# A change to a kernel

A Trainium2 kernel in raw Bass. Each change is traced through the code before it is run; then its result is given, and at the end why.

## The kernel

This version passes the check below. Parts that the changes do not touch are left out, as marked.

~~~python
from contextlib import ExitStack
import numpy as np
import concourse.bass as bass
from concourse import mybir
F32, BF16, I32 = mybir.dt.float32, mybir.dt.bfloat16, mybir.dt.int32
ACT = mybir.ActivationFunctionType
ALU = mybir.AluOpType
AX = mybir.AxisListType
P = 128
B, S, D = 8, 256, 256
NT = B * S // P
H, DH = 16, 16
HU = 8
# ... lines 14 to 42 left out
        if self.reg is None and self.c in SPLIT_AT:
# ... lines 44 to 46 left out
def wait(e, sem, value):
    if not isinstance(value, int):
        e.wait_ge(sem, value)
        if e.engine in TICKS:
            e.sem_inc(TICKS[e.engine], 1)
    elif value > 0:
        e.wait_ge(sem, value)
LOOP_FROM, LOOPS = 3, 2
GROUPS = ((0, 2), (2, 4), (4, 8), (8, 12), (12, 16))
# ... lines 56 to 70 left out
def attention(nc, top, a, K):
    x_sb, ctx_sb, gates, identf = K["x"], K["ctx"], K["gates"], K["identf"]
    rows_ln, route = K["ln_b"], K["route"]
    x, ctx_in, g_x, g_f = a["x"], a["ctx_1024"], a["g_xattn"], a["g_ffn"]
    with ExitStack() as ctx:
        sb = lambda n, s, d: ctx.enter_context(nc.sbuf_tensor("a_" + n, s, d))
        ps = lambda n, s, d: ctx.enter_context(nc.psum_tensor(n, s, d))
        sem = top
# ... lines 79 to 89 left out
        nm = sb("nm", [P, 2, HU, 2], F32)
# ... lines 91 to 95 left out
        rz = sb("rz", [P, 2, 4], F32)
# ... lines 97 to 101 left out
        M = ps("M", [P, 512], F32)
# ... lines 103 to 107 left out
        s_st, s_rs, s_dv, s_mr = sem("s_st"), sem("s_rs"), sem("s_dv"), sem("s_mr")
# ... lines 109 to 115 left out
        s_xw, s_zr, s_nm = sem("s_xw"), sem("s_zr"), sem("s_nm")
        lin = K["lin"]
# ... lines 118 to 120 left out
        logits = M[:, 0:NT * E0].rearrange("p (t e) -> p t e", e=E0)
        route.place_banks(xT_turned, logits)
        def sync(e):
            def load(dst, src, i, s):
                t0, t1 = GROUPS[i]
# ... lines 126 to 189 left out
        def pool(e):
# ... lines 191 to 242 left out
            def step(n):
# ... lines 244 to 278 left out
                if n.valid():
                    r = n.mod(4)
                    wait(e, s_pv, (n - 4).times(2, 3))
                    e.tensor_copy(v32[:, r, :, :, 0:DH],
                                  ctx_sb[:, bass.ds(n.tile(), 2), P * n.mod(2):P * n.mod(2) + P].rearrange(
# ... lines 284 to 305 left out
        def scalar(e):
            def normalise(n):
                wait(e, s_tt, (n - 2).times(1, 1))
                for c in range(2):
                    t = n.tile() + c
                    e.activation(qn[:, n.mod(2), c:c + 1, :], x_sb[:, bass.ds(t, 1), P * n.mod(2):P * n.mod(2) + P],
                                 ACT.Identity, bias=nmr[:, bass.ds(t, 1)], scale=rstd[:, bass.ds(t, 1)]).then_inc(s_qn, 1)
# ... lines 313 to 403 left out
        def vector(e):
# ... lines 405 to 408 left out
            def statistics(g):
                t0, t1 = GROUPS[g]
# ... lines 411 to 424 left out
            def ones(r):
# ... lines 426 to 428 left out
            def norm(m, g):
# ... lines 430 to 439 left out
                c0 = P * m.mod(2) + 4 * DH * g
# ... lines 441 to 528 left out
        def tensor(e):
# ... lines 530 to 545 left out
            def pass1(n, h):
# ... lines 547 to 550 left out
                for c in range(2):
                    dst = S1[h % 2]
# ... lines 553 to 640 left out
class Chain:
    def __init__(self, e, sem, count=0):
        self.e, self.sem, self.count = e, sem, count
    def __call__(self, ins):
        ins.then_inc(self.sem, 1)
        self.count += 1
        self.e.wait_ge(self.sem, self.count)
# ... lines 648 to 650 left out
E1 = 8
# ... lines 652 to 665 left out
    def __init__(self, sem, name, x_sb, tmp, eps=1e-5):
        self.stats, self.mv, self.vare, self.mhalf, self.rstd, self.nmr = tmp
        self.x, self.eps = x_sb, eps
        self.s_st, self.s_mv, self.s_var, self.s_rs, self.s_nm = (
            sem(name + n) for n in ("_stats", "_mv", "_var", "_rstd", "_nmr"))
# ... lines 671 to 690 left out
class Router:
    def __init__(self, sb, K):
        self.K = K
# ... lines 694 to 701 left out
        self.xT = flat[:, 1, :].rearrange("p (u a b t) -> p u a b t", a=2, b=2, t=P)
    def place_banks(self, T, logits):
        self.T, self.logits = T, logits
# ... lines 705 to 708 left out
    def normalise(self, e, first, end):
        e.wait_ge(self.norm.s_nm, 1 + max(g for g, (t0, _) in enumerate(NORM_GROUPS) if t0 <= first))
        for t in range(first, end):
            e.tensor_scalar(self.xn[:, t, :], self.K["x"][:, t, :], self.norm.rstd[:, t:t + 1], self.norm.nmr[:, t:t + 1],
                            ALU.mult, ALU.add).then_inc(self.s_ln, 1)
    def normalise_scalar(self, e, first, end):
        e.wait_ge(self.norm.s_nm, 1 + max(g for g, (t0, _) in enumerate(NORM_GROUPS) if t0 <= first))
        for t in range(first, end):
            e.activation(self.xn[:, t, :], self.K["x"][:, t, :], ACT.Identity, bias=self.norm.nmr[:, t:t + 1],
                         scale=self.norm.rstd[:, t:t + 1]).then_inc(self.s_la, 1)
# ... lines 719 to 752 left out
    c(e.tensor_reduce(mx, lg, axis=AX.X, op=ALU.max))
# ... lines 754 to 757 left out
def keep_clock(e, bank, K, n):
    for _ in range(n):
        e.matmul(bank, K["onesb"][:], K["onesb"][:, 0:1].to_broadcast([P, bank.shape[1]]), start=True, stop=True)
# ... lines 761 to 769 left out
    def __init__(self, sync, tensor, scalar, vector, pool, stored, gates=None, late=None):
        self.sync, self.tensor, self.scalar, self.vector, self.pool = sync, tensor, scalar, vector, pool
        self.stored, self.gates, self.late = stored, gates, late
def tile_banks(nc, ctx, pre):
    ps = lambda n, s: ctx.enter_context(nc.psum_tensor(pre + n, s, F32))
    HP, T = [ps(f"HP{i}", [P, NJ, P]) for i in range(2)], [ps(f"T{i}", [P, 512]) for i in range(2)]
    return HP, [ps(f"Y{i}", [P, 512]) for i in (1, 0)][::-1], T
def expert_tiles(nc, sem, pre, K, tiles, rows_dram, y_dram, table, func, cols, load, load_small, side, head, banks):
    w1, w2, s_w1, s_w2, ready = K["w1"], K["w2"], K["s_w1"], K["s_w2"], K["w_ready"]
    WR = len(s_w1)
    GR, YR = 8, 4
    AHEAD = GR - 2
    with ExitStack() as ctx:
        sb = lambda n, s, d: ctx.enter_context(nc.sbuf_tensor(pre + n, s, d))
# ... lines 784 to 789 left out
        HP, Y, T = banks
        states = [t[:] for t in T] + [HP[i // 2][:, i % 2 * 4:i % 2 * 4 + 4, :].rearrange("p a b -> p (a b)") for i in range(4)]
        turned, product = [t[:, 0:D] for t in T], [HP[1][:, 4 * i:4 * i + 4, :].rearrange("p a b -> p (a b)") for i in range(2)]
        s_rw = [sem(f"{pre}rw{i}") for i in range(GR)]
# ... lines 794 to 799 left out
        with nc.Block(no_gpsimd_drain=True) as block:
            @block.sync
            def _(e):
# ... lines 803 to 817 left out
                e.wait_ge(s_rw[1], 16)
                head.late(e)
                for n in range(tiles):
                    weights(n + (WR - 1), False)
# ... lines 822 to 827 stand in the diff
                side.load_rows(e)
            @block.tensor
            def _(e):
                def turn_rows(n):
                    wait(e, s_rw[n % GR], landed(n, GR))
                    wait(e, s_te, n - 1)
                    for k in range(2):
                        i = e.transpose(T[n % 2][:, P * k:P * k + P], rows[:, n % GR, P * k:P * k + P], K["identf"][:])
# ... lines 836 to 858 left out
                side.tensor_head(e, turned, product, Y[1][:, 0:D])
                turn_rows(0)
                for n in range(tiles + 1):
                    if n < tiles:
                        up(n)
                    if n == 0:
                        side.tensor_free(e, NT)
                    if n + 1 < tiles:
                        turn_rows(n + 1)
                    if n == 2:
# ... lines 869 to 875 stand in the diff
            def _(e):
                head.scalar(e)
                side.scalar_head(e, turned, product)
                for n in range(tiles):
# ... lines 880 to 882 left out
                    for j in range(NJ):
                        if j % 4 == 0:
                            wait(e, s_hp, 2 * n + j // 4 + 1)
                        i = e.activation(hT[:, r, j, :], HP[r][:, j, :], func, bias=col[:, n % 4, j:j + 1])
                        if j % 4 == 3:
# ... lines 888 to 893 stand in the diff
                    r = n % 2
                    wait(e, s_t, n + 1)
# ... lines 896 to 904 left out
                side.vector_head(e)
                evac(0)
                side.complete(e, 0)
                for n in range(tiles + 1):
                    if n + 1 < tiles:
                        evac(n + 1)
                    side.vector(e, n, Y[1][:, 0:D])
# ... lines 912 to 917 stand in the diff
                    r = n % GR
                    wait(e, s_t, n - GR + 1)
                    e.indirect_dma_start(rows[:, r], None, rows_dram, bass.IndirectOffsetOnAxis(ap=table[:, n, 0:1], axis=0),
                                         bounds_check=TOK - 1, oob_is_err=False).then_inc(s_rw[r], 16)
# ... lines 922 to 929 left out
                for n in range(tiles + 1):
                    if n + AHEAD < tiles:
                        fetch(n + AHEAD)
# ... lines 933 to 938 stand in the diff
    return n + sum(mixed_tile(m) is not None for m in range(n))
def last_entry(n):
    return entry_of(n) + (mixed_tile(n) is not None)
def top2_tiles(nc, sem, K, table, table2, cols, load, load_small, load_lane, load_lane_small, out, s_gt, head, banks):
# ... lines 943 to 945 left out
    GR, YR = 8, 4
    AHEAD = GR - 2
    with ExitStack() as ctx:
        sb = lambda n, s: ctx.enter_context(nc.sbuf_tensor("e1_" + n, s, F32))
# ... lines 950 to 957 left out
        HP, Y, T = banks
        flatHP = [v[:].rearrange("p j t -> p (j t)") for v in HP]
        s_rw = [sem(f"e1_rw{i}") for i in range(GR)]
# ... lines 961 to 982 left out
        with nc.Block(no_gpsimd_drain=True) as block:
# ... lines 984 to 1139 left out
            def _(e):
# ... lines 1141 to 1159 left out
                def add_biases(n):
# ... lines 1161 to 1164 left out
                    for b in range(2):
                        half = slice(512 * b, 512 * b + 512)
# ... lines 1167 to 1232 left out
    for dst, pattern, base, mul in ((place, [[1, P]], 0, 0), (part, [[0, NT]], 0, 1), (ttile, [[1, NT]], k * NT, 0)):
# ... lines 1234 to 1280 left out
def switch_layer(nc, sem, a, K, before):
    gates, route = K["gates"], K["route"]
    with ExitStack() as ctx:
        sb = lambda n, s, d: ctx.enter_context(nc.sbuf_tensor("b_" + n, s, d))
# ... lines 1285 to 1288 left out
        lin = K["lin"]
        lin.place(ctx, nc)
        with ExitStack() as c2:
            sb2 = lambda n, s, d: c2.enter_context(nc.sbuf_tensor("b_" + n, s, d))
            lg, w, ex = (sb2(n, [P, NT, E0], F32) for n in ("lg", "w", "ex"))
# ... lines 1294 to 1300 left out
            t1 = sb2("t1", [P, 8, NT], F32)
# ... lines 1302 to 1307 left out
            s_cn, s_ex, s_r2, s_io, s_tab, s_oh = (sem("b_" + n) for n in ("cn", "ex", "r2", "io", "tab", "oh"))
# ... lines 1309 to 1425 left out
            def load_small(e, n, col, s_col, b2, s_b2):
                e.dma_start(col, b1T[:, bass.ds(n.times(NJ), NJ)]).then_inc(s_col, 16)
                e.dma_start(b2, a["L0_ffn_b2"][bass.ds(n.times(1), 1), :].to_broadcast([P, D])).then_inc(s_b2, 16)
            expert_tiles(nc, sem, "e0_", K, E0, K["rows"], K["y0"], table, ACT.Relu, NJ, load, load_small, lin,
                         Head(route_sync, route_tensor, route_scalar, route_vector, route_pool, stored, late=late), banks)
def load_w0(e, a, n, second, dst, s):
    if second:
        src = a["L0_ffn_W2"].rearrange("e (j p) d -> p (e j) d", p=P)[:, bass.ds(n.times(NJ), NJ), :]
    else:
        src = a["L0_ffn_W1"].rearrange("e (k p) f -> p (e k) f", p=P)[:, bass.ds(n.times(2), 2), :]
    e.dma_start(dst, src).then_inc(s, 16)
# ... lines 1437 to 1439 left out
class KeysValues:
    def __init__(self, a, sb, sem, K, rows):
# ... lines 1442 to 1451 stand in the diff
        self.s_wkv, self.s_w, self.n_w = sem("c_wkv"), sem("c_w"), 16 * 8
        self.s_y0 = [sem(f"c_y0{i}") for i in range(len(Y0_GROUPS))]
# ... lines 1454 to 1468 left out
    def load_rows(self, e):
        for (t0, t1), s in zip(Y0_GROUPS, self.s_y0):
            e.dma_start(self.y0[:, t0:t1, :], self.K["y0"].rearrange("(t p) d -> p t d", p=P)[:, t0:t1, :]).then_inc(s, 16)
    def load_kv(self, e):
        half = lambda n: self.a["L1_xattn_" + n].rearrange("(k p) n -> p k n", p=P)
        e.dma_start(self.wkv[:, :, 0:D], half("wk")).then_inc(self.s_wkv, 16)
        e.dma_start(self.wkv[:, :, D:2 * D], half("wv")).then_inc(self.s_wkv, 16)
    def load(self, e):
        a, s = self.a, self.s_w
        half = lambda n: a["L1_xattn_" + n].rearrange("(k p) n -> p k n", p=P)
        row = lambda n: a["L1_xattn_" + n].rearrange("(o n) -> o n", o=1)
        e.dma_start(self.wq[:], half("wq")).then_inc(s, 16)
        e.dma_start(self.wd[:], half("dense_w")).then_inc(s, 16)
        e.dma_start(self.gam[:], row("ln_gamma").to_broadcast([P, D])).then_inc(s, 16)
        e.dma_start(self.bet[:], row("ln_beta").to_broadcast([P, D])).then_inc(s, 16)
        e.dma_start(self.db[:], row("dense_b")).then_inc(s, 16)
# ... lines 1485 to 1494 stand in the diff
        c(e.affine_select(out=headm[:], in_=headm[:], compare_op=ALU.is_ge, fill=0.0, base=0,
                          pattern=[[-DH, HU]], channel_multiplier=1))
        c(e.affine_select(out=headm[:], in_=headm[:], compare_op=ALU.is_ge, fill=0.0, base=DH - 1,
                          pattern=[[DH, HU]], channel_multiplier=-1))
        c(e.tensor_copy(mask[:, 0:P].rearrange("p (h d) -> p h d", d=DH),
                        headm[:].unsqueeze(2).to_broadcast([P, HU, DH])))
        c(e.tensor_copy(mask[:, P:HW], headm[:]))
    def state(self, e, b, bank, s):
        for h in range(2):
            for c in range(2):
                t = 2 * b + c
                i = e.matmul(bank[:, 0:P + 1] if h == 0 else bank[:, D:D + P + 1], self.key[:, t, P * h:P * h + P],
                             self.values[:, self.slot(t), (P + 1) * h:(P + 1) * h + P + 1], start=(c == 0), stop=(c == 1))
        i.then_inc(s, 1)
    def block_diagonal(self, e, b, bank, s):
# ... lines 1510 to 1523 left out
        sb = lambda n, s: ctx.enter_context(nc.sbuf_tensor("kv_" + n, s, F32))
        self.st, self.mv, self.rs = sb("st", [P, 2, 2, 6]), sb("mv", [P, 2, 2, 2]), sb("rs", [P, 2, 2])
        self.tk = sb("tk", [P, 2, 2 * D])
        self.ones = sb("ones", [P, P])
# ... lines 1528 to 1532 left out
    def constants(self, e):
        e.memset(self.ones[:], 1.0 / D).then_inc(self.s_kg, 1)
# ... lines 1535 to 1611 left out
        for i, raw in enumerate((self.key[:, t, :], self.value(t))):
# ... lines 1613 to 1616 left out
    def complete(self, e, t):
        r = t % 2
        e.wait_ge(self.s_ks, t + 1)
        e.reciprocal(self.rs[:, r, :], self.rs[:, r, :]).then_inc(self.s_kf, 1)
        wait(e, self.s_kd, t - 1)
        for i, raw in enumerate((self.key[:, t, :], self.value(t))):
            e.scalar_tensor_tensor(self.tk[:, r, D * i:D * i + D], raw, self.mv[:, r, i, 0:1],
                                   self.gam[:], ALU.subtract, ALU.mult).then_inc(self.s_kf, 1)
        for i in range(2):
            e.wait_ge(self.s_kf, 5 * t + 2 + i)
            e.scalar_tensor_tensor(self.tk[:, r, D * i:D * i + D], self.tk[:, r, D * i:D * i + D], self.rs[:, r, i:i + 1],
                                   self.bet[:], ALU.mult, ALU.add).then_inc(self.s_kf, 1)
        e.wait_ge(self.s_kf, 5 * t + 4)
        e.tensor_scalar(self.key[:, t, :], self.tk[:, r, 0:D], 0.0, EPS_K, ALU.max, ALU.add).then_inc(self.s_kz, 1)
# ... lines 1631 to 1642 left out
    def pool(self, e, n):
# ... lines 1644 to 1649 left out
        if n < NT:
            t = n
            em = self.ccol[:, t:t + 1]
# ... lines 1653 to 1659 left out
VW = D + 2
LEAD = 2
# ... lines 1662 to 1679 stand in the diff
        rs = sb("rs", [P, 2, 1])
        qh = sb("qh", [P, 2, D])
        qT, qr = sb("qT", [P, 2, 2, P]), sb("qr", [P, 2, 2, P])
        zr = sb("zr", [P, 2, 2, HU])
        att, mixed = sb("att", [P, 4, D]), sb("mixed", [P, 4, D])
        K["lane_biases"], K["lane_hidden"] = att[:].rearrange("p n d -> p (n d)"), lin.wkv[:].rearrange("p k n -> p (k n)")
        aT = sb("aT", [P, 2, 2, P])
        dn = sb("dn", [P, 2, D])
# ... lines 1688 to 1709 stand in the diff
        (s_cst, s_gb, s_db, s_kv, s_bd, s_ad, s_tx, s_xe, s_u, s_bn, s_rc, s_ap, s_qt, s_qe, s_rl, s_at, s_z, s_an, s_ot, s_oe,
         s_dd, s_d2, s_r2, s_dn, s_gm, s_x2) = (sem("c_" + n) for n in (
             "cst", "gb", "dbt", "kv", "bd", "ad", "tx", "xe", "u", "bn", "rc", "ap", "qt", "qe", "rl", "at", "z", "an", "ot", "oe",
             "dd", "d2", "r2", "dn", "gm", "x2"))
        LAG = 8
        END = NT + LAG + 4
# ... lines 1716 to 1733 stand in the diff
                    e.dma_start(flat[b, :, P * (t % 2):P * (t % 2) + P, :].rearrange("h n d -> n h d"),
                                att[:, t % 4, :].rearrange("p (h d) -> p h d", d=DH)).then_inc(s_fl[b % 2], 16)
                e.wait_ge(s_fl[b % 2], 32 * (b // 2 + 1))
                for t in (2 * b, 2 * b + 1):
                    wait(e, s_ot, t - 3)
# ... lines 1739 to 1744 stand in the diff
            c = Chain(e, s_cst)
            c(e.memset(eps[:, 0:1], EPS_LN * 1e-5))
            c(e.memset(eps[:, 1:2], EPS_LN))
            c(e.memset(eps[:, 2:3], EPS_Z * EPS_Z))
# ... lines 1749 to 1760 stand in the diff
            def rectified(t):
                r = t % 2
                e.wait_ge(s_qe, t + 1)
                wait(e, s_at, t - 1)
                e.tensor_tensor(qr[:, r], qT[:, r], eps[:, 3:4].unsqueeze(2).to_broadcast([P, 2, P]), ALU.add).then_inc(s_rl, 1)
            def scaled(t):
                r = t % 2
                e.wait_ge(s_dn, t + 1)
                e.tensor_tensor(dn[:, r], dn[:, r], gam[:], ALU.mult).then_inc(s_gm, 1)
                e.wait_ge(s_gm, 2 * t + 1)
                e.tensor_tensor(dn[:, r], dn[:, r], bet[:], ALU.add).then_inc(s_gm, 1)
# ... lines 1772 to 1789 stand in the diff
            def key_values(b):
                wait(e, s_bd, 2 * (b - STATES_EARLY - 1))
                lin.state(e, b, banks[b % 2], s_kv)
            def turn_x(t):
                e.wait_ge(s_ad, t + 1)
                wait(e, s_xe, t)
                for k in range(2):
                    i = e.transpose(TX[:, P * k:P * k + P], x_sb[:, t, P * k:P * k + P], K["identf"][:])
                i.then_inc(s_tx, 1)
            def queries(t):
# ... lines 1800 to 1806 stand in the diff
                wait(e, s_qe, t)
                for h in range(2):
                    i = e.transpose(QT[:, P * h:P * h + P], qh[:, t % 2, P * h:P * h + P], K["identf"][:])
                i.then_inc(s_qt, 1)
# ... lines 1811 to 1864 stand in the diff
                    turn_x(i - 1)
                if 0 <= i - 4 < NT:
                    attend(i - 4)
                if 0 <= i - LAG < NT:
# ... lines 1869 to 1885 stand in the diff
                    if t == t0:
                        e.wait_ge(s, 16)
                e.activation(y0[:, t, :], y0[:, t, :], ACT.Copy, scale=K["gk0"][:, t:t + 1]).then_inc(s_yg, 1)
# ... lines 1889 to 1891 left out
            def move_x(t):
                e.wait_ge(s_tx, t + 1)
                wait(e, s_u, t - 1)
                e.activation(xT[:, t % 2].rearrange("p k t -> p (k t)"), TX[:, 0:D], ACT.Copy).then_inc(s_xe, 1)
# ... lines 1896 to 1902 stand in the diff
                for h in range(2):
                    i = e.activation(qT[:, t % 2, h, :], QT[:, P * h:P * h + P], ACT.Relu,
                                     bias=lin.ccol[:, NT + 2 + h:NT + 3 + h], scale=lin.ccol[:, NT + h:NT + h + 1])
                i.then_inc(s_qe, 1)
            def root(t):
                e.wait_ge(s_vq, t + 1)
                e.activation(rs[:, t % 2], rs[:, t % 2], ACT.Sqrt, bias=eps[:, 0:1]).then_inc(s_sq, 1)
            def root_out(t):
                e.wait_ge(s_d2, 2 * t + 2)
                e.activation(rs2[:, t % 2], mv2[:, t % 2, 1:2], ACT.Sqrt, bias=eps[:, 1:2]).then_inc(s_s2, 1)
            def move_out(t):
                e.wait_ge(s_ot, t + 1)
                wait(e, s_dd, t - 1)
                e.activation(aT[:, t % 2].rearrange("p k t -> p (k t)"), OT[:, 0:D], ACT.Copy).then_inc(s_oe, 1)
            def apply_out(t):
                e.wait_ge(s_r2, t + 1)
                wait(e, s_x2, t - 1)
                e.activation(dn[:, t % 2, :], DN[t % 2], ACT.Copy, scale=rs2[:, t % 2]).then_inc(s_dn, 1)
# ... lines 1921 to 1930 stand in the diff
                if 0 <= i - LAG - 1 < NT:
                    root_out(i - LAG - 1)
                if 0 <= i - 2 < NT:
                    root(i - 2)
                if 0 <= i - LAG < NT:
                    move_out(i - LAG)
# ... lines 1937 to 1939 left out
                    apply(i - 2)
# ... lines 1941 to 1954 stand in the diff
                lin.block_diagonal(e, b, banks[b % 2], s_bd)
            def add_expert(t):
                e.wait_ge(s_yg, t + 1)
                e.tensor_tensor(x_sb[:, t, :], x_sb[:, t, :], y0[:, t, :], ALU.add).then_inc(s_ad, 1)
            def measure_x(t):
                e.wait_ge(s_ad, t + 1)
                e.bn_stats(st[:, t % 4, 0, :], x_sb[:, t, :]).then_inc(s_bn, 1)
            def measure(t):
                r = t % 2
                e.wait_ge(s_u, t + 1)
                e.bn_stats(st[:, t % 4, 1, :], U[r]).then_inc(s_bn, 1)
# ... lines 1966 to 1971 left out
                wait(e, s_ap, t - 1)
                e.scalar_tensor_tensor(rs[:, r], mvx[:, r, 1:2], EPS_LN, mvu[:, r, 1:2], ALU.mult, ALU.add).then_inc(s_vq, 1)
            def inverse(t):
                e.wait_ge(s_sq, t + 1)
                e.reciprocal(rs[:, t % 2], rs[:, t % 2]).then_inc(s_rc, 1)
            def inverse_out(t):
                e.wait_ge(s_s2, t + 1)
                e.reciprocal(rs2[:, t % 2], rs2[:, t % 2]).then_inc(s_r2, 1)
            def divide(t):
# ... lines 1981 to 1984 left out
                e.tensor_scalar(zr[:, r], AT[:, :, P:HW], EPS_K, None, ALU.add).then_inc(s_z, 1)
# ... lines 1986 to 1988 left out
                e.tensor_tensor(att[:, t % 4, :].rearrange("p (h g d) -> p h g d", h=2, d=DH),
                                AT[:, :, 0:P].rearrange("p h (g d) -> p h g d", d=DH),
                                zr[:, r].unsqueeze(3).to_broadcast([P, 2, HU, DH]), ALU.mult).then_inc(s_an, 1)
            def measure_out(t):
                e.wait_ge(s_dd, t + 1)
                e.bn_stats(st2[:, t % 2, :], DN[t % 2]).then_inc(s_d2, 1)
                e.wait_ge(s_d2, 2 * t + 1)
                e.bn_aggr(mv2[:, t % 2, :], st2[:, t % 2, :]).then_inc(s_d2, 1)
            def measure_z(t):
                e.wait_ge(s_x2, t + 1)
# ... lines 1999 to 2015 stand in the diff
                    add_expert(i)
                if i < NT:
                    measure_x(i)
                if STATES_EARLY <= i < B:
# ... lines 2020 to 2022 left out
                if 0 <= i - LAG - 1 < NT:
# ... lines 2024 to 2041 stand in the diff
    par, lg = K["top"]["par"], K["top"]["lg"]
    with ExitStack() as ctx:
        sb = lambda n, s, d=F32: ctx.enter_context(nc.sbuf_tensor("d_" + n, s, d))
# ... lines 2045 to 2052 left out
        def entry(e, n, k, top):
            return e.value_load(etab[0:1, k, bass.ds(n.times(1), 1)], min_val=0, max_val=top)
        def load(e, n, second, dst, s, free):
# ... lines 2056 to 2061 left out
            e.dma_start(dst, src, **({} if n.reg is None and n.c < 2 else {"cond": new})).then_inc(s, 16)
# ... lines 2063 to 2066 left out
        def load_lane(e, c, l, second, dst, s):
# ... lines 2068 to 2072 left out
            e.dma_start(dst, src, cond=lane_entry(e, c, l, 1, 1)).then_inc(s, 16)
        def load_lane_small(e, c, l, col, s_col, b1, s_b1, b2, s_b2):
            x = lane_entry(e, c, l, 0, E1 - 1)
            e.dma_start(col, par[:, bass.ds(x, 1), NJ:N_COL]).then_inc(s_col, 16)
            e.dma_start(b1, a["L1_ffn_b1"][bass.ds(x, 1), :].to_broadcast([LANE, FF])).then_inc(s_b1, 16)
            e.dma_start(b2, a["L1_ffn_b2"][bass.ds(x, 1), :].to_broadcast([LANE, D])).then_inc(s_b2, 16)
        def load_small(e, n, col, s_col, b2, s_b2):
            x = entry(e, n, 0, E1 - 1)
            e.dma_start(col, par[:, bass.ds(x, 1), :]).then_inc(s_col, 16)
# ... lines 2082 to 2093 left out
        with ExitStack() as c2:
            sb2 = lambda n, s, d=F32: c2.enter_context(nc.sbuf_tensor("d_" + n, s, d))
# ... lines 2096 to 2100 left out
            t1 = sb2("t1", [P, 12, NT])
# ... lines 2102 to 2127 left out
            s_cn, s_ex, s_r2, s_io = (sem("d_" + n) for n in ("cn", "ex", "r2", "io"))
# ... lines 2129 to 2299 left out
def program(nc, a, out):
    with ExitStack() as ctx:
        sb = lambda n, s, d: ctx.enter_context(nc.sbuf_tensor(n, s, d))
        sem = lambda n: ctx.enter_context(nc.semaphore(n))
        K = {"x": sb("x_sb", [P, NT + 2, D], F32), "ctx": sb("ctx_sb", [P, NT + 2, D], F32),
             "gates": sb("gates", [P, 8], F32)}
        for q in (mybir.EngineType.Pool, mybir.EngineType.SP):
            TICKS[q] = ctx.enter_context(nc.semaphore(f"tick_{len(TICKS)}"))
        K["identf"] = sb("identf", [P, P], F32)
        K["onesf"] = sb("onesf", [1, P], F32)
        K["onesb"] = sb("onesb", [P, P], BF16)
# ... lines 2311 to 2324 left out
        K["lin"] = KeysValues(a, sb, sem, K, rows)
        K["route"] = Router(sb, K)
        K["z"] = rows
        K["top"] = {"par": sb("top_par", [P, E1, N_COL], F32), "lg": sb("top_lg", [P, NT, E1], F32)}
        K["s_kept"] = sem("s_kept")
        with expert_weights(nc, sem, "w0_", K, 4):
            K["w_ready"] = 4
            K["lin"].stage()
            with Phase(nc) as phase:
# ... lines 2334 to 2336 left out
                states = ExitStack()
# ... lines 2338 to 2357 left out
~~~

## The check

Each version is built for the chip and then run in the instruction-level simulator with its race detector on. The run must end, and the outputs must be finite and agree with the reference within bounds. A version can fail by a data race, a semaphore race, a deadlock, NaN or inf, wrong values, a read of memory that it has not written, or a refusal by the build. The simulator fills memory that was never written with NaN and refuses most reads of bytes that still belong to an earlier tile.

## Change 1, to the kernel above

~~~diff
--- before.py
+++ after.py
@@ -822,6 +822,7 @@
                     weights(n + (WR - 2), True)
                     if n + 2 < tiles:
                         small(n + 2)
+                    side.load_router(e, n - 4)
                 e.wait_ge(s_h, 2 * tiles)
                 for r in range(YR):
                     e.wait_ge(s_st[r], landed(tiles - 1 - (tiles - 1 - r) % YR, YR))
@@ -869,7 +870,9 @@
                         e.wait_ge(side.s_cw, 2)
                     if n >= 1:
                         down(n - 1)
+                side.turn_router(e, states[4])
                 side.tensor_tail(e, states)
+                side.sum_router(e, states[5])
                 e.wait_ge(s_y, tiles - 1)
                 keep_clock(e, Y[0][:], K, 4)
             @block.scalar
@@ -888,6 +891,7 @@
                             i.then_inc(s_h, 1)
                     if n + LEAD < NT:
                         side.scalar(e, n + LEAD)
+                side.keep_router(e, states[4])
             @block.vector
             def _(e):
                 def evac(n):
@@ -912,6 +916,8 @@
                     if n >= 1:
                         out(n - 1)
                 side.vector_tail(e, states)
+                side.centre_router(e, states[5])
+                e.wait_ge(side.s_rz, 1)
             @block.gpsimd
             def _(e):
                 def fetch(n):
@@ -933,6 +939,7 @@
                     side.pool(e, n)
                     if n >= 1:
                         store(n - 1)
+                side.scale_router(e)
 def mixed_tile(n):
     return SEQ[n] - PAIRS if SEQ[n] >= PAIRS else None
 def entry_of(n):
@@ -1442,10 +1449,13 @@
         self.a, self.K, self.key = a, K, rows
         self.wkv = sb("c_wkv", [P, 2, 2 * D], F32)
         self.ctxT = sb("c_ctxT", [P, 2, 2, P], F32)
-        self.wq = sb("c_wq", [P, 2, D], F32)
-        self.wd = sb("c_wd", [P, 2, D], F32)
+        self.wq_all, self.wd_all = sb("c_wq", [P, 2, D + E1], F32), sb("c_wd", [P, 2, D + E1], F32)
+        self.wq, self.wd = self.wq_all[:, :, 0:D], self.wd_all[:, :, 0:D]
         self.gam, self.bet = sb("c_gam", [P, D], F32), sb("c_bet", [P, D], F32)
-        self.db = sb("c_db", [1, D], F32)
+        self.db_all = sb("c_db", [1, D + E1], F32)
+        self.db = self.db_all[:, 0:D]
+        self.s_raw, self.s_rp, self.s_rc, self.s_rw, self.s_rs, self.s_rz = (
+            sem("c_" + n) for n in ("raw", "params_turned", "params_kept", "router_scaled", "router_sums", "router_centred"))
         self.crow = sb("c_row", [ROWS, P], F32)
         self.ccol = sb("c_col", [P, ROWS], F32)
         self.values = K["ctx"][:].rearrange("p t d -> p (t d)")[:, 0:VSLOTS * VW].rearrange("p (t w) -> p t w", w=VW)
@@ -1485,10 +1495,45 @@
         e.dma_start(self.crow[0:NT, :], a["mask_BxS2_ff1"].rearrange("b (c p) -> (b c) p", p=P)).then_inc(s, 16)
         e.dma_start(self.crow[NT:NT + 2, :], a["L1_xattn_ln_gamma"].rearrange("(k p) -> k p", p=P)).then_inc(s, 16)
         e.dma_start(self.crow[NT + 2:ROWS, :], a["L1_xattn_ln_beta"].rearrange("(k p) -> k p", p=P)).then_inc(s, 16)
+    def load_router(self, e, n):
+        a, raw = self.a, self.raw
+        half = lambda m: a["L1_ffn_" + m].rearrange("e (k i) -> (e k) i", i=P)
+        line = lambda m: a["L1_ffn_" + m].rearrange("(k i) -> k i", i=P)
+        pieces = [(raw[R_B1:R_G, :], a["L1_ffn_b1"].rearrange("e (j i) -> (e j) i", i=P)), (raw[R_G:R_B, :], half("ln_g")),
+                  (raw[R_B:R_W, :], half("ln_b")), (raw[R_W:R_RG, :], half("router_w")), (raw[R_RG:R_RB, :], line("rn_g")),
+                  (raw[R_RB:R_END, :], line("rn_b")),
+                  (self.rb[:], a["L1_ffn_router_b"].rearrange("(o n) -> o n", o=1).to_broadcast([P, E1]))]
+        if 0 <= n < len(pieces):
+            e.dma_start(*pieces[n]).then_inc(self.s_raw, 16)
+    def turn_router(self, e, bank):
+        e.wait_ge(self.s_raw, 16 * 7)
+        e.transpose(bank[:, 0:R_END], self.raw[:], self.K["identf"][0:R_END, 0:R_END]).then_inc(self.s_rp, 1)
+    def keep_router(self, e, bank):
+        e.wait_ge(self.s_rp, 1)
+        e.activation(self.colT[:], bank[:, 0:R_END], ACT.Copy).then_inc(self.s_rc, 1)
+    def scale_router(self, e):
+        e.wait_ge(self.s_rc, 1)
+        for k in range(2):
+            for i, r0 in enumerate((R_RG, R_RB)):
+                m = e.tensor_scalar(self.wrb[:, k, E1 * i:E1 * i + E1], self.colT[:, R_W + k:R_RG:2],
+                                    self.colT[:, r0 + k:r0 + k + 1], None, ALU.mult)
+        m.then_inc(self.s_rw, 1)
+    def sum_router(self, e, bank):
+        e.wait_ge(self.s_rw, 1)
+        for k in range(2):
+            i = e.matmul(bank[:, 0:2 * E1], self.ones[:], self.wrb[:, k, :], start=(k == 0), stop=(k == 1))
+        i.then_inc(self.s_rs, 1)
+    def centre_router(self, e, bank):
+        e.wait_ge(self.s_rs, 1)
+        for k in range(2):
+            e.scalar_tensor_tensor(self.wq_all[:, k, D:D + E1], bank[:, 0:E1], -1.0, self.wrb[:, k, 0:E1], ALU.mult, ALU.add)
+        e.scalar_tensor_tensor(self.rbw[:], bank[:, E1:2 * E1], float(D), self.rb[:], ALU.mult, ALU.add).then_inc(self.s_rz, 1)
     def place_states(self, ctx, nc):
         sb = lambda n, s: ctx.enter_context(nc.sbuf_tensor("kv_" + n, s, F32))
         self.headm, self.mask = sb("headm", [P, HU]), sb("mask", [P, HW])
         self.bd = sb("bd", [P, B, 2, HW])
+        self.raw, self.colT = sb("raw", [R_END, P]), sb("colT", [P, R_END])
+        self.wrb, self.rb, self.rbw = sb("wrb", [P, 2, 2 * E1]), sb("rb", [P, E1]), sb("rbw", [P, E1])
     def head_mask(self, e):
         c, headm, mask = Chain(e, self.s_hm), self.headm, self.mask
         c(e.memset(headm[:], 1.0))
@@ -1662,18 +1707,20 @@
 Y0_GROUPS = ((0, 2), (2, 6), (6, NT))
 VSLOTS = 17
 STATES_EARLY = 4
+SHIFTED, SHIFT_AT = ((0, 6), (6, 12), (12, NT)), (8, 14, 18)
 N_COL = NJ + 4
 R_B1, R_G, R_B, R_W, R_RG, R_RB, R_END = 0, 64, 80, 96, 112, 114, 116
 EPS_Z = 1e-5
 def linear_attention(nc, sem, a, K, out, states):
     x_sb, gates, lin = K["x"], K["gates"], K["lin"]
-    wq, wd, db, gam, bet = lin.wq, lin.wd, lin.db, lin.gam, lin.bet
+    wq, wd, db, gam, bet = lin.wq_all, lin.wd_all, lin.db_all, lin.gam, lin.bet
+    DE = D + E1
     with ExitStack() as ctx:
         sb = lambda n, s, d=F32: states.enter_context(nc.sbuf_tensor("c_" + n, s, d))
         ps = lambda n: ctx.enter_context(nc.psum_tensor("c_" + n, [P, 512], F32))
         y0, s_y0 = lin.y0, lin.s_y0
         bd = lin.bd
-        dbt, dbr, db3 = sb("dbt", [1, 3, D], BF16), sb("dbr", [1, D]), sb("db3", [3, D], BF16)
+        dbt, dbr, db3 = sb("dbt", [1, 3, DE], BF16), sb("dbr", [1, DE]), sb("db3", [3, DE], BF16)
         xT = sb("xT", [P, 2, 2, P])
         st = sb("st", [P, 4, 2, 6])
         mvx, mvu = sb("mvx", [P, 2, 2]), sb("mvu", [P, 2, 2])
@@ -1688,22 +1735,23 @@
         st2, mv2, rs2 = sb("st2", [P, 2, 6]), sb("mv2", [P, 2, 2]), sb("rs2", [P, 2, 1])
         eps = sb("eps", [P, 4])
         top = K["top"]
-        raw, colT, rb = sb("raw", [R_END, P]), sb("colT", [P, R_END]), sb("rb", [P, E1])
-        onesq, wr, wb = sb("onesq", [P, P]), sb("wr", [P, 2, E1]), sb("wb", [P, 2, E1])
-        rbw = sb("rbw", [P, E1])
+        colT, rbw = lin.colT, lin.rbw
+        onesq, gw, bw = sb("onesq", [P, P]), sb("gw", [P, 2, E1]), sb("bw", [P, 2, E1])
+        wdT, dbT, bwr = sb("wdT", [P, 2, 2, P]), sb("dbT", [P, 2]), sb("bwr", [P, E1])
+        xw, lsum, nm = sb("xw", [P, NT, E1]), sb("lsum", [P, NT, E1]), sb("nm", [P, NT, 1])
         std, mvd, rd = sb("std", [P, NT, 6]), sb("mvd", [P, NT, 2]), sb("rd", [P, NT, 1])
-        z, zT = K["z"], sb("zT", [P, 4, 2, P])
+        z = K["z"]
         flat = nc.dram_tensor("c_flat", [B, H, S, DH], F32, kind="Internal").ap()
         TX, QT, OT, AT = (ps(n) for n in ("TX", "QT", "OT", "AT"))
-        params = AT[:, 0:R_END]
+        WT, WS = AT.rearrange("p (n k i) -> p n k i", n=2, i=P), OT
         AT = AT[:, 0:2 * HW].rearrange("p (h w) -> p h w", h=2)
         UB, DNB = ([ps(f"{n}{i}") for i in range(2)] for n in ("U", "DN"))
         U, DN = ([v[:, 0:D] for v in ring] for ring in (UB, DNB))
+        UW, DW = ([v[:, D:DE] for v in ring] for ring in (UB, DNB))
         banks = DNB
-        ZT, LG = [TX[:, 0:D], UB[1][:, 0:D]], UB[0][:, 0:NT * E1].rearrange("p (t e) -> p t e", e=E1)
-        s_raw, s_cl, s_wr, s_rbm, s_rb = (sem("c_" + n) for n in ("raw", "cl", "wr", "rbm", "rbw"))
-        s_ds, s_rz, s_zi, s_zz, s_zt, s_ze, s_lg, s_lge = (
-            sem("c_" + n) for n in ("ds", "rz", "zi", "zz", "zt", "ze", "lg", "lge"))
+        s_gw, s_wt, s_wk, s_ws, s_we, s_bw, s_ls = (
+            sem("c_" + n) for n in ("gains", "dense_turned", "dense_kept", "folded", "folded_kept", "shift_added", "lsum"))
+        s_ds, s_rz, s_zi, s_zz, s_nm, s_lge = (sem("c_" + n) for n in ("ds", "rz", "zi", "zz", "nm", "lge"))
         s_fl = [sem(f"c_fl{i}") for i in range(2)]
         s_mi = [sem(f"c_mi{i}") for i in range(4)]
         s_vq, s_sq, s_s2, s_d3, s_yg = sem("c_vq"), sem("c_sq"), sem("c_s2"), sem("c_d3"), sem("c_yg")
@@ -1716,18 +1764,6 @@
         def tiles_at(i):
             return [t for t in range(NT) if max(t + LAG + 2, NT + 1 + t // 2) == i]
         def sync(e):
-            half = lambda n: a["L1_ffn_" + n].rearrange("e (k i) -> (e k) i", i=P)
-            line = lambda n: a["L1_ffn_" + n].rearrange("(k i) -> k i", i=P)
-            e.dma_start(raw[R_B1:R_G, :], a["L1_ffn_b1"].rearrange("e (j i) -> (e j) i", i=P)).then_inc(s_raw, 16)
-            e.dma_start(raw[R_G:R_B, :], half("ln_g")).then_inc(s_raw, 16)
-            e.dma_start(raw[R_B:R_W, :], half("ln_b")).then_inc(s_raw, 16)
-            e.dma_start(raw[R_W:R_RG, :], half("router_w")).then_inc(s_raw, 16)
-            e.dma_start(raw[R_RG:R_RB, :], line("rn_g")).then_inc(s_raw, 16)
-            e.dma_start(raw[R_RB:R_END, :], line("rn_b")).then_inc(s_raw, 16)
-            e.dma_start(rb[:], a["L1_ffn_router_b"].rearrange("(o n) -> o n", o=1).to_broadcast([P, E1])).then_inc(s_raw, 16)
-            e.wait_ge(s_db, 4)
-            for j in range(3):
-                e.dma_start(db3[j:j + 1, :], dbt[0:1, j, :]).then_inc(s_d3, 16)
             for b in range(B):
                 for t in (2 * b, 2 * b + 1):
                     e.wait_ge(s_an, t + 1)
@@ -1739,6 +1775,10 @@
                     e.dma_start(mixed[:, t % 4, :],
                                 flat[b].rearrange("h (r i) d -> (h r) (i d)", i=DH)[P * (t % 2):P * (t % 2) + P, :]
                                 ).then_inc(s_mi[t % 4], 16)
+                if b == 0:
+                    e.wait_ge(s_db, 4)
+                    for j in range(3):
+                        e.dma_start(db3[j:j + 1, :], dbt[0:1, j, :]).then_inc(s_d3, 16)
             store_rows(e, out.rearrange("b s d -> (b s) d"), x_sb, K["s_kept"], ready=lambda g: e.wait_ge(s_x2, GT * g + GT))
             store_rows(e, K["rows"], z, K["s_kept"], ready=lambda g: e.wait_ge(s_zz, GT * g + GT))
         def pool(e):
@@ -1749,12 +1789,23 @@
             c(e.memset(onesq[:], 1.0))
             c(e.memset(eps[:, 3:4], EPS_K))
             assert c.count == 5
-            d = Chain(e, s_db)
-            d(e.tensor_copy(dbt[:, 0, :], db[:]))
-            d(e.tensor_tensor(dbr[:], db[:], dbt[:, 0, :], ALU.subtract))
-            d(e.tensor_copy(dbt[:, 1, :], dbr[:]))
-            d(e.tensor_tensor(dbt[:, 2, :], dbr[:], dbt[:, 1, :], ALU.subtract))
-            assert d.count == 4
+            for k in range(2):
+                for dst, c0 in ((gw, NT), (bw, NT + 2)):
+                    m = e.tensor_scalar(dst[:, k, :], wq[:, k, D:DE], lin.ccol[:, c0 + k:c0 + k + 1], gates[:, 3:4], ALU.mult, ALU.mult)
+            m.then_inc(s_gw, 1)
+            def shift_parts():
+                e.wait_ge(s_we, 3)
+                d = Chain(e, s_db)
+                d(e.tensor_copy(dbt[:, 0, :], db[:]))
+                d(e.tensor_tensor(dbr[:], db[:], dbt[:, 0, :], ALU.subtract))
+                d(e.tensor_copy(dbt[:, 1, :], dbr[:]))
+                d(e.tensor_tensor(dbt[:, 2, :], dbr[:], dbt[:, 1, :], ALU.subtract))
+                assert d.count == 4
+            def shift_logits(t0, t1):
+                e.wait_ge(s_we, 3)
+                e.wait_ge(s_ap, t1)
+                e.tensor_tensor(xw[:, t0:t1, :], xw[:, t0:t1, :], bwr[:].unsqueeze(1).to_broadcast([P, t1 - t0, E1]), ALU.add
+                                ).then_inc(s_bw, 1)
             for w in (gam, bet):
                 e.tensor_scalar(w[:], w[:], gates[:, 3:4], None, ALU.mult).then_inc(s_gb, 1)
             e.wait_ge(s_gb, 2)
@@ -1772,18 +1823,18 @@
                 e.wait_ge(s_gm, 2 * t + 2)
                 e.tensor_tensor(x_sb[:, t, :], x_sb[:, t, :], dn[:, r], ALU.add).then_inc(s_x2, 1)
             def columns():
-                e.wait_ge(s_cl, 2)
                 for dst, r0, n in ((0, R_B1, NJ), (NJ, R_G, 2), (NJ + 2, R_B, 2)):
                     e.tensor_copy(top["par"][:, :, dst:dst + n], colT[:, r0:r0 + n * E1].rearrange("p (e n) -> p e n", n=n))
-                for k in range(2):
-                    for dst, r0 in ((wr, R_RG), (wb, R_RB)):
-                        i = e.tensor_scalar(dst[:, k, :], colT[:, R_W + k:R_RG:2], colT[:, r0 + k:r0 + k + 1], None, ALU.mult)
-                i.then_inc(s_wr, 1)
             for i in range(END):
-                if i == 4:
+                if i == 2:
                     columns()
                 if 0 <= i - 3 < NT:
                     rectified(i - 3)
+                if i == 5:
+                    shift_parts()
+                for (t0, t1), at in zip(SHIFTED, SHIFT_AT):
+                    if i == at:
+                        shift_logits(t0, t1)
                 if 0 <= i - LAG - 1 < NT:
                     scaled(i - LAG - 1)
         def tensor(e):
@@ -1800,7 +1851,7 @@
                 e.wait_ge(s_xe, t + 1)
                 wait(e, s_ap, t - 1)
                 for k in range(2):
-                    i = e.matmul(U[t % 2], xT[:, t % 2, k, :], wq[:, k, :], start=(k == 0), stop=(k == 1))
+                    i = e.matmul(UB[t % 2][:, 0:DE], xT[:, t % 2, k, :], wq[:, k, :], start=(k == 0), stop=(k == 1))
                 i.then_inc(s_u, 1)
             def turn_q(t):
                 e.wait_ge(s_ap, t + 1)
@@ -1811,54 +1862,51 @@
             def attend(t):
                 e.wait_ge(s_rl, t + 1)
                 wait(e, s_bd, 2 * (t // 2 + 1 - STATES_EARLY))
-                e.wait_ge(s_cl, 2)
+                wait(e, s_wk, 1 if t == 0 else 0)
                 wait(e, s_an, t)
                 for h in range(2):
                     i = e.matmul(AT[:, h, :], qr[:, t % 2, h, :], bd[:, t // 2, h, :], start=True, stop=True)
                 i.then_inc(s_at, 1)
             def turn_out(t):
                 e.wait_ge(s_mi[t % 4], 16 * (t // 4 + 1))
+                wait(e, s_we, 3 if t == 0 else 0)
                 wait(e, s_oe, t)
                 for h in range(2):
                     i = e.transpose(OT[:, P * h:P * h + P], mixed[:, t % 4, P * h:P * h + P], K["identf"][:])
                 i.then_inc(s_ot, 1)
             def dense(t, ahead):
                 wait(e, s_dn, t - 1)
-                e.wait_ge(s_rb, 1)
+                wait(e, s_ls, t - 1)
                 keep_clock(e, DNB[t % 2][:], K, ahead)
                 e.wait_ge(s_oe, t + 1)
                 e.wait_ge(s_bd, 2 * (B - STATES_EARLY))
                 for k in range(2):
-                    e.matmul(DN[t % 2], aT[:, t % 2, k, :], wd[:, k, :], start=(k == 0), stop=False)
+                    e.matmul(DNB[t % 2][:, 0:DE], aT[:, t % 2, k, :], wd[:, k, :], start=(k == 0), stop=False)
                 wait(e, s_d3, 48 if t == 0 else 0)
-                e.matmul(DN[t % 2], K["onesb"][0:3, :], db3[:], start=False, stop=True).then_inc(s_dd, 1)
-            def turn_params():
-                e.wait_ge(s_raw, 16 * 7)
-                e.transpose(params, raw[:], K["identf"][0:R_END, 0:R_END]).then_inc(s_cl, 1)
-            def router_bias():
-                e.wait_ge(s_wr, 1)
+                e.matmul(DNB[t % 2][:, 0:DE], K["onesb"][0:3, :], db3[:], start=False, stop=True).then_inc(s_dd, 1)
+            def turn_dense():
+                for n in range(2):
+                    for k in range(2):
+                        e.transpose(WT[:, n, k, :], wd[:, k, P * n:P * n + P], K["identf"][:])
+                for n in range(2):
+                    i = e.transpose(WS[:, n:n + 1], db[0:1, P * n:P * n + P], K["identf"][0:1, 0:1])
+                i.then_inc(s_wt, 1)
+            def fold():
+                e.wait_ge(s_wk, 2)
+                e.wait_ge(s_gw, 1)
                 e.wait_ge(s_cst, 5)
-                e.wait_ge(s_bd, 2 * (B - 1 - STATES_EARLY))
                 for k in range(2):
-                    i = e.matmul(DNB[0][:, 0:E1], onesq[:], wb[:, k, :], start=(k == 0), stop=(k == 1))
-                i.then_inc(s_rbm, 1)
-            def turn_z(t):
-                e.wait_ge(s_zz, t + 1)
-                wait(e, s_ze, t - 1)
-                for k in range(2):
-                    i = e.transpose(ZT[t % 2][:, P * k:P * k + P], z[:, t, P * k:P * k + P], K["identf"][:])
-                i.then_inc(s_zt, 1)
-            def logits(t):
-                e.wait_ge(s_ze, t + 1)
-                for k in range(2):
-                    i = e.matmul(LG[:, t, :], zT[:, t % 4, k, :], wr[:, k, :], start=(k == 0), stop=(k == 1))
-                i.then_inc(s_lg, 1)
+                    for n in range(2):
+                        e.matmul(WS[:, 8 + E1 * k:8 + E1 * k + E1], wdT[:, n, k, :], gw[:, n, :], start=(n == 0), stop=(n == 1))
+                for n in range(2):
+                    e.matmul(WS[0:1, 32:32 + E1], dbT[:, n:n + 1], gw[:, n, :], start=(n == 0), stop=(n == 1))
+                for n in range(2):
+                    i = e.matmul(WS[:, 48:48 + E1], onesq[:], bw[:, n, :], start=(n == 0), stop=(n == 1))
+                i.then_inc(s_ws, 1)
             keep_clock(e, QT[:], K, 6)
             for i in range(END):
-                if i > NT + LAG:
-                    keep_clock(e, QT[:], K, 4)
                 if 0 <= i - LAG - 1 < NT:
-                    dense(i - LAG - 1, 0 if i < NT else 4 if i < NT + 2 else 2)
+                    dense(i - LAG - 1, 0 if i < NT else 4 if i < NT + 2 else 0)
                 if 0 <= i - 3 < NT:
                     turn_q(i - 3)
                 if 0 <= i - 1 < NT:
@@ -1869,17 +1917,16 @@
                     turn_out(i - LAG)
                 if 0 <= i - 1 < NT:
                     queries(i - 1)
-                if i == 2:
-                    turn_params()
-                if i == 8:
-                    router_bias()
+                if i == 1:
+                    turn_dense()
+                if i == 3:
+                    fold()
                 if STATES_EARLY <= i + 1 < B:
                     key_values(i + 1)
-                for t in tiles_at(i - 2):
-                    logits(t)
-                for t in tiles_at(i - 1):
-                    turn_z(t)
-            e.wait_ge(s_lge, 1)
+                if i >= NT + 2:
+                    wait(e, s_xe, NT)
+                    keep_clock(e, TX[:], K, 5)
+            e.wait_ge(s_lge, NT)
         def scalar(e):
             def gated(t):
                 for (t0, t1), s in zip(Y0_GROUPS, s_y0):
@@ -1896,7 +1943,17 @@
             def apply(t):
                 e.wait_ge(s_rc, t + 1)
                 wait(e, s_qt, t - 1)
+                e.activation(xw[:, t, :], UW[t % 2], ACT.Copy)
                 e.activation(qh[:, t % 2, :], U[t % 2], ACT.Copy, scale=rs[:, t % 2]).then_inc(s_ap, 1)
+            def keep_dense():
+                e.wait_ge(s_wt, 1)
+                e.activation(wdT[:], WT, ACT.Copy).then_inc(s_wk, 1)
+                e.activation(dbT[:], WS[:, 0:2], ACT.Copy).then_inc(s_wk, 1)
+            def keep_folded():
+                e.wait_ge(s_ws, 1)
+                e.activation(wd[:, :, D:DE], WS[:, 8:8 + 2 * E1].rearrange("p (k e) -> p k e", e=E1), ACT.Copy).then_inc(s_we, 1)
+                e.activation(db[:, D:DE], WS[0:1, 32:32 + E1], ACT.Copy).then_inc(s_we, 1)
+                e.activation(bwr[:], WS[:, 48:48 + E1], ACT.Copy).then_inc(s_we, 1)
             def move_q(t):
                 e.wait_ge(s_qt, t + 1)
                 wait(e, s_rl, t - 1)
@@ -1921,10 +1978,9 @@
             def root_z(t):
                 e.wait_ge(s_ds, 2 * t + 2)
                 e.activation(rd[:, t], mvd[:, t, 1:2], ACT.Sqrt, bias=eps[:, 2:3], scale=1.0 + EPS_Z).then_inc(s_rz, 1)
-            def move_z(t):
-                e.wait_ge(s_zt, t + 1)
-                wait(e, s_lg, t - 3)
-                e.activation(zT[:, t % 4].rearrange("p k t -> p (k t)"), ZT[t % 2], ACT.Copy).then_inc(s_ze, 1)
+            def normalise(t):
+                e.wait_ge(s_nm, t + 1)
+                e.activation(z[:, t, :], x_sb[:, t, :], ACT.Identity, bias=nm[:, t], scale=rd[:, t]).then_inc(s_zz, 1)
             for i in range(END):
                 if 0 <= i - 1 < NT:
                     move_x(i - 1)
@@ -1941,14 +1997,15 @@
                 if 0 <= i - LAG - 1 < NT:
                     apply_out(i - LAG - 1)
                 if i == 2:
-                    e.wait_ge(s_cl, 1)
-                    e.activation(colT[:], params, ACT.Copy).then_inc(s_cl, 1)
+                    keep_dense()
+                if i == 4:
+                    keep_folded()
                 if i + 2 < NT:
                     gated(i + 2)
-                for t in tiles_at(i - 1):
-                    move_z(t)
                 for t in tiles_at(i):
                     root_z(t)
+                for t in tiles_at(i - 1):
+                    normalise(t)
         def vector(e):
             def block_diagonal(b):
                 e.wait_ge(s_kv, b + 1 - STATES_EARLY)
@@ -1999,17 +2056,24 @@
                 e.bn_stats(std[:, t, :], x_sb[:, t, :]).then_inc(s_ds, 1)
                 e.wait_ge(s_ds, 2 * t + 1)
                 e.bn_aggr(mvd[:, t, :], std[:, t, :]).then_inc(s_ds, 1)
-            def normalise(t):
+            def weigh(t):
+                r = t % 2
+                e.wait_ge(s_r2, t + 1)
+                e.wait_ge(s_bw, 1 + sum(t >= t1 for t0, t1 in SHIFTED))
+                e.scalar_tensor_tensor(lsum[:, t, :], DW[r], rs2[:, r], xw[:, t, :], ALU.mult, ALU.add).then_inc(s_ls, 1)
+            def complete(t):
                 e.wait_ge(s_rz, t + 1)
                 e.reciprocal(rd[:, t], rd[:, t]).then_inc(s_zi, 1)
                 e.wait_ge(s_zi, t + 1)
-                e.tensor_scalar(z[:, t, :], x_sb[:, t, :], mvd[:, t, 0:1], rd[:, t], ALU.subtract, ALU.mult).then_inc(s_zz, 1)
+                e.wait_ge(s_ls, t + 1)
+                e.scalar_tensor_tensor(top["lg"][:, t, :], lsum[:, t, :], rd[:, t], rbw[:], ALU.mult, ALU.add).then_inc(s_lge, 1)
+                e.scalar_tensor_tensor(nm[:, t], mvd[:, t, 0:1], -1.0, rd[:, t], ALU.mult, ALU.mult).then_inc(s_nm, 1)
             for i in range(END):
                 if 0 <= i - LAG - 1 < NT:
                     measure_out(i - LAG - 1)
                 for t in tiles_at(i - 1):
                     if t < NT - 2:
-                        normalise(t)
+                        complete(t)
                 if 0 <= i - 2 < NT:
                     measure(i - 2)
                 if i < NT:
@@ -2024,18 +2088,13 @@
                     inverse_out(i - LAG - 1)
                 if 0 <= i - 4 < NT:
                     divide(i - 4)
-                if i == 8:
-                    e.wait_ge(s_raw, 16 * 7)
-                    e.wait_ge(s_rbm, 1)
-                    e.tensor_tensor(rbw[:], DNB[0][:, 0:E1], rb[:], ALU.add).then_inc(s_rb, 1)
+                if 0 <= i - LAG - 1 < NT:
+                    weigh(i - LAG - 1)
                 for t in tiles_at(i):
                     measure_z(t)
                     if t >= NT - 2:
-                        normalise(t)
-            e.wait_ge(s_lg, NT)
-            e.wait_ge(s_rb, 1)
-            e.tensor_tensor(top["lg"][:], LG, rbw[:].unsqueeze(1).to_broadcast([P, NT, E1]), ALU.add).then_inc(s_lge, 1)
-            e.wait_ge(s_lge, 1)
+                        complete(t)
+            e.wait_ge(s_lge, NT)
         return Head(sync, tensor, scalar, vector, pool, None)
 def top2_layer(nc, sem, a, K, out, before):
     x_sb, gates = K["x"], K["gates"]
~~~

### Trace

1. Hunks in the diff's order.
 - Expert sync loop: adds `side.load_router(e, n - 4)`; seven DMAs, `s_raw`.
 - Expert tensor: adds `turn_router` (`states[4]`) and `sum_router` (`states[5]`) around `tensor_tail`.
 - Expert scalar, vector, pool: add `keep_router`, `centre_router` with a wait on `s_rz`, and `scale_router`.
 - `KeysValues`: `wq_all`, `wd_all`, `db_all` grow from 256 to 264 columns; six semaphores; `raw`, `colT`, `wrb`, `rb`, `rbw` move to `place_states`.
 - `linear_attention` buffers: `zT`, `wr`, `wb` go; `gw`, `bw`, `wdT`, `dbT`, `bwr`, `xw`, `lsum`, `nm` come. `WT` is the AT bank, `WS` is OT, and `UW`, `DW` are columns 256:264 of the U and DN rings.
 - Sync: router loads go; the `db3` DMAs move behind b == 0.
 - Pool: adds `gw`/`bw`, `shift_parts`, `shift_logits`; `columns` moves to i == 2.
 - Tensor: adds `turn_dense`, `fold`; drops `turn_params`, `router_bias`, `turn_z`, `logits`.
 - Scalar: adds `keep_dense`, `keep_folded`, `normalise` and a copy in `apply`.
 - Vector: adds `weigh`, `complete`; drops `normalise`, the `rbw` add and the final `lg` add.

2. Are all seven router pieces issued? Pieces 0 to 6 go out at n = 4 to 10. The row ranges 0:64, 64:80, 80:96, 96:112, 112:114, 114:116 fill all 116 rows of `raw`, and `rb` is the seventh, so `s_raw` reaches 112, as `wait_ge(self.s_raw, 16 * 7)` asks. E0 is not printed. The scalar loop feeds `side.scalar(e, n + LEAD)` up to tile 15, which suggests at least 14 tiles. On that inference the count closes.

3. Which banks do the router steps take? `states` lists T0, T1, then HP halves; index 4 is `HP[1][:, 0:4]`, index 5 `HP[1][:, 4:8]`, each 512 fp32, one bank. `turn_router` follows `down(tiles - 1)`, which consumes the last `hT`. The exact `s_h` wait in `down`, and the banks of `tensor_tail`, are left out; STATES_EARLY is 4 and fits indices 0 to 3.

4. Chain: tensor `s_rp` 1, scalar `s_rc` 1, pool `s_rw` 1, tensor `s_rs` 1, vector `s_rz` 1. Each wait sits after its engine's loop, and no printed wait makes an earlier member need a later one. Each `centre_router` instruction has one PSUM input. GpSimd touches only `colT` and `wrb`, both SBUF. `colT[:, R_W + k:R_RG:2]` gives 8 columns. The result is `wrb` minus its mean, with `ones` holding 1/D, and `rbw` is D times the other mean plus `rb`. It closes.

5. Is the algebra right? With centred weights Wc, the logit is rd * (x_new . Wc) + `rbw`. `U` columns 256:264 give x . Wc. `gw` is Wc * gamma * gate and `bw` is Wc * beta * gate, using `ccol` columns NT and NT + 2. `fold` puts wd @ `gw` in WS 8:24, db @ `gw` in 32:40 and the column sum of `bw` in 48:56. `keep_folded` reads exactly those columns. `weigh` adds DW * rs2 to the shifted `xw`; `complete` multiplies by rd. This matches x + dn * gam + bet.

6. PSUM groups in WS: each accumulation has n = 0 with start and n = 1 with stop before the next begins, so the bank-wide bit clear described by the Trainium skill on PSUM harms no open group. `WT` is 2*2*128 = 512 columns, one bank. U and DN outputs of 264 columns also fit.

7. Does the start-up deadlock? `turn_dense` is at tensor i = 1, `keep_dense` at scalar i = 2 (`s_wk` 2), `fold` at tensor i = 3, `keep_folded` at scalar i = 4 (`s_we` 3), `shift_parts` at pool i = 5. `attend(0)` at i = 4 waits `s_wk` 1 before it overwrites AT; `turn_out(0)` at i = 8 waits `s_we` 3 before it overwrites OT. `dense(0)` at i = 9 therefore reads finished `wd` tails. Sync takes `s_db` 4 after the b = 0 transfers, and `dense(0)` waits `s_d3` 48. No cycle appears.

8. `shift_logits`: i = 8 needs `s_ap` 6 from `apply(5)` at scalar i = 7; i = 14 needs 12 from i = 13; i = 18 needs 16 from i = 17. `weigh` waits `s_bw` 1 for t = 0..5, 2 for 6..11, 3 for 12..15. The new `xw` copy precedes the `qh` activation that increments `s_ap` on the strictly FIFO ScalarE, and sits behind `s_rc`, so `measure` has left that U bank.

9. Tail: `tiles_at` gives t = 0, 1 at 17, t = 8 at 21, t = 14 at 24, t = 15 at 25. `complete` keeps this order and reaches `s_lge` 16. `normalise(15)` runs at i = 26, below END = 28. It writes `z`, the old key rows, after `s_nm`; vector has already waited `s_kv`, so the key reads are over.

10. Who reads the DN bank, and in what order? `dense(t)` writes `DNB[t % 2]`; `measure_out` reads it on VectorE; `inverse_out` increments `s_r2`. ScalarE then has `e.wait_ge(s_r2, t + 1)` and `e.activation(dn[:, t % 2, :], DN[t % 2], ...)`. VectorE has `e.wait_ge(s_r2, t + 1)`, the `s_bw` wait, and `e.scalar_tensor_tensor(lsum[:, t, :], DW[r], ...)`. Does anything order these two reads? `s_ls` is waited by `dense` and `complete`, and `s_dn` by `dense` and pool; neither reader waits for the other.

11. Trip i = 20, t = 11, bank `DNB[1]`: `divide(16)` is outside NT, `s_bw` 2 dates from pool i = 14, and `weigh(11)` follows `inverse_out(11)` on VectorE. The same `s_r2` 12 releases `apply_out(11)` on ScalarE. Columns 0:256 and 256:264 lie in one 2 KiB bank, all four quadrants. The Trainium skill on PSUM states that two engines on one bank and quadrant collide, ScalarE read with VectorE read and disjoint columns included. The pair is left unordered.

12. Was this pair present before? Earlier, `measure_out` was the only VectorE reader of an output tile, and it is ordered before `apply_out` through `s_d2` and `s_r2`. The added read makes a new conflict. The next writer is safe: `dense` waits both `s_dn` and `s_ls` at t - 1.

13. Remaining: `AT.rearrange` is called on the tensor itself where neighbours index first; whether the builder accepts that is not printed. In the linear layer `zT`, `wr` and `wb` free 4224 bytes against under 4 KiB added, so no space concern shows there.

14. Weighing: values, counts and waits close on the printed lines. The one definite fault is the unordered ScalarE and VectorE read of the same DN bank, which recurs for every tile. It counts as a bank conflict if the detector takes read against read as the chip does; a detector that ignores two reads would let the version pass. The forecast is a PSUM bank conflict, held with moderate confidence.

Verdict before the run: it fails with a data race (chance of passing: 45 in 100).

### Result

The version failed with a data race.

~~~text
PsumBankConflict: PSUM bank conflict (core 0): DVE READ(c_DN0) and the earlier Activation READ(c_DN0) both use PSUM bank 6, partitions 0-31, and nothing orders them: the earlier instruction is Activation instruction #437 and engine DVE is only synchronized with Activation instructions through #431.
Prior Instruction I-11872 : ACT Activation wait:S[c_r2]>=1 out=[dt.float32@c_dn_set:[[512, 128], [1, 256]]] in=[dt.float32@c_DN0_set:[[512, 128], [1, 256]], 0, dt.float32@c_rs2_set:[[2, 128], [1, 1]], 0] func=ActivationFunctionType.Copy  update:S[c_dn]++1
Current Instruction I-12778 : DVE TensorScalarPtr wait:S[c_shift_added]>=1 out=[dt.float32@c_lsum_set:[[128, 128], [1, 8]]] in=[dt.float32@c_DN0_set+256:[[512, 128], [1, 8]], dt.float32@c_rs2_set:[[2, 128], [1, 1]], dt.float32@c_xw_set:[[128, 128], [1, 8]]] op0=AluOpType.mult reverse0=False op1=AluOpType.add reverse1=False apply_transpose=False is_tensor_scalar_addr=False is_scalar_tensor_tensor=True is_tensor_tensor_scan=False negate_second_output=False  update:S[c_lsum]++1
~~~

## Trying a fix

Steps 10 to 12 found this fault. The message shows it at tile 0: Activation #437, `apply_out`, waits `c_r2` >= 1 and reads `c_DN0`, while DVE's `weigh` reads columns from 256 of bank 6 and knows Activation only through #431. `weigh` has to wait for `s_dn`.

~~~diff
--- before.py
+++ after.py
@@ -2061,4 +2061,5 @@
                 e.wait_ge(s_r2, t + 1)
                 e.wait_ge(s_bw, 1 + sum(t >= t1 for t0, t1 in SHIFTED))
+                e.wait_ge(s_dn, t + 1)
                 e.scalar_tensor_tensor(lsum[:, t, :], DW[r], rs2[:, r], xw[:, t, :], ALU.mult, ALU.add).then_inc(s_ls, 1)
             def complete(t):
~~~

`apply_out(t)` raises `s_dn` to t + 1 after its read, so `weigh(t)` then reads the bank alone, for every tile. It needs `s_r2` t + 1, given earlier by `inverse_out(t)`, and `s_x2` t - 1, given by pool two trips before; after `weigh` a vector trip holds only `measure_z` and `complete`, which `apply_out` does not need. No deadlock shows. A later fault, hidden so far in the tail or the next layer, is the remaining risk; a pass is likely. Chance of passing: 85 in 100.

The patched version passed the check.

The run confirms that waiting for `s_dn` in `weigh(t)` orders the two reads of every tile and that no deadlock follows; the patched version was not run on a chip. The patch cures the fault and keeps the whole change. It gives up the chance that `weigh(t)`, and the VectorE instructions queued behind it, run beside `apply_out(t)`. A wait for `s_ls` in `apply_out` would give the opposite order; it was not tried.

## Why change 1 failed

Two engines must not read one PSUM bank and quadrant together, even at disjoint columns; the message and the Trainium skill on PSUM give this rule. Before the change `measure_out` was VectorE's only read of an output tile, and it came ahead of `apply_out` through `s_d2` and `s_r2`. A chip would be harmed whenever the reads overlap: the skill page reports an error status and mostly wrong data for the readers.

The trace in hindsight. Step 10 decided it by asking what orders the two reads behind `s_r2`; step 11 applied the bank rule at tile 11, and the message shows the same pair at tile 0. Step 1 has one slip: it lists `wrb` among the buffers that move, but `wrb` is new and stands in for `wr` and `wb`. The doubt in step 14, whether the detector counts read against read, is settled: it does. The doubt in step 13 about `AT.rearrange` is settled too, since the version built and ran. Step 2 rested on an inferred tile count, because E0 is not printed; step 3 left `down` and `tensor_tail` open, as their lines are left out. The patched version leaves the `AT.rearrange` line and the router steps alone and passes the check.

To carry over. When a change adds an access to a PSUM bank that another engine also reads or writes in the same 32-partition quadrant, check that one of the two accesses waits for the other, directly or through a chain of waits. Two reads need this as well: both waiting for the same producer semaphore does not order them, and disjoint columns of the bank do not help.
